# Full pre-norm block in raw Bass: two-head pipelined attention with split float32r scores, then top-1 MoE dispatch, expert FFN and combine

A Trainium2 kernel in raw Bass, reviewed for correctness before it was run.

## The reference

~~~python
import numpy as np
import jax
import jax.numpy as jnp
def _softmax(x, axis=-1):
    return jax.nn.softmax(x, axis=axis)
def _gelu(x):
    return jax.nn.gelu(x, approximate=True)
def _silu(x):
    return jax.nn.silu(x)
def _sigmoid(x):
    return jax.nn.sigmoid(x)
def _layernorm(x, axis=-1, eps=1e-05):
    m = jnp.mean(x, axis=axis, keepdims=True)
    v = jnp.var(x, axis=axis, keepdims=True)
    return (x - m) / jnp.sqrt(v + eps)
def _scatter_add(tgt, idx, src, axis=0):
    return tgt.at[idx].add(src)
def _segment_sum(src, seg, n):
    return jax.ops.segment_sum(src, seg, n)
kernel_name = 'mk_seq_preln_d1_jaxref_r8_a2981b'
def setup_inputs(seed: int=0):
    np.random.seed(seed)
    _w = jnp.asarray
    def _L0_attn_setup():
        import jax, jax.numpy as jnp
        import numpy as np
        D_K, D_MODEL, NUM_HEADS = (64, 128, 16)
        def _xavier(key, shape):
            fan_in, fan_out = (shape[-2], shape[-1])
            limit = float(np.sqrt(6.0 / (fan_in + fan_out)))
            return jax.random.uniform(key, shape, jnp.float32, -limit, limit)
        key = jax.random.key(seed)
        kx, kq, kk, kv, ko = jax.random.split(key, 5)
        x = jax.random.normal(kx, (2, 256, D_MODEL), dtype=jnp.float32)
        w_q = _xavier(kq, (NUM_HEADS, D_MODEL, D_K))
        w_k = _xavier(kk, (NUM_HEADS, D_MODEL, D_K))
        w_v = _xavier(kv, (NUM_HEADS, D_MODEL, D_K))
        w_o = _xavier(ko, (NUM_HEADS * D_K, D_MODEL))
        return {'x': x, 'w_q': w_q, 'w_k': w_k, 'w_v': w_v, 'w_o': w_o}
    _L0_attn_in = _L0_attn_setup()
    def _L0_ffn_setup():
        import math
        import jax, jax.numpy as jnp
        import numpy as np
        B, S, D, F, E = (8, 256, 128, 512, 8)
        CAPACITY_FACTOR = 1.0
        key = jax.random.key(seed)
        k1, k2, k3, k4 = jax.random.split(key, 4)
        x = jax.random.normal(k1, (B, S, D), dtype=jnp.float32)
        Wr = jax.random.normal(k2, (D, E), dtype=jnp.float32) * (1.0 / math.sqrt(D))
        W1 = jax.random.normal(k3, (E, D, F), dtype=jnp.float32) * (1.0 / math.sqrt(D))
        W2 = jax.random.normal(k4, (E, F, D), dtype=jnp.float32) * (1.0 / math.sqrt(F))
        return {'x': x, 'Wr': Wr, 'W1': W1, 'W2': W2}
    _L0_ffn_in = _L0_ffn_setup()
    _d = {'L0_attn_x': _L0_attn_in['x'], 'L0_attn_w_q': _L0_attn_in['w_q'], 'L0_attn_w_k': _L0_attn_in['w_k'], 'L0_attn_w_v': _L0_attn_in['w_v'], 'L0_attn_w_o': _L0_attn_in['w_o'], 'L0_ffn_Wr': _L0_ffn_in['Wr'], 'L0_ffn_W1': _L0_ffn_in['W1'], 'L0_ffn_W2': _L0_ffn_in['W2']}
    _x0 = _d['L0_attn_x']
    _d['L0_attn_x'] = jax.random.normal(jax.random.fold_in(jax.random.key(seed), 1), (4, 1024, 128), dtype=_x0.dtype)
    del _x0
    return _d
def reference(L0_attn_x, L0_attn_w_q, L0_attn_w_k, L0_attn_w_v, L0_attn_w_o, L0_ffn_Wr, L0_ffn_W1, L0_ffn_W2):
    def _L0_attn_ref(x, w_q, w_k, w_v, w_o):
        import jax, jax.numpy as jnp
        import numpy as np
        D_K, D_MODEL, NUM_HEADS = (64, 128, 16)
        def _xavier(key, shape):
            fan_in, fan_out = (shape[-2], shape[-1])
            limit = float(np.sqrt(6.0 / (fan_in + fan_out)))
            return jax.random.uniform(key, shape, jnp.float32, -limit, limit)
        scale = 1.0 / jnp.sqrt(jnp.asarray(D_K, dtype=jnp.float32))
        q = jnp.einsum('bsd,hdk->bhsk', x, w_q)
        k = jnp.einsum('bsd,hdk->bhsk', x, w_k)
        v = jnp.einsum('bsd,hdk->bhsk', x, w_v)
        scores = jnp.einsum('bhqk,bhmk->bhqm', q, k) * scale
        weights = jax.nn.softmax(scores, axis=-1)
        z = jnp.einsum('bhqm,bhmk->bhqk', weights, v)
        b, h, s, dk = z.shape
        z = jnp.transpose(z, (0, 2, 1, 3)).reshape(b, s, h * dk)
        z = jnp.einsum('bse,ed->bsd', z, w_o)
        return x + z
    def _L0_ffn_ref(x, Wr, W1, W2):
        import math
        import jax, jax.numpy as jnp
        import numpy as np
        B, S, D, F, E = (8, 256, 128, 512, 8)
        CAPACITY_FACTOR = 1.0
        b, s, d = x.shape
        t = b * s
        cap = max(math.ceil(t * CAPACITY_FACTOR / E), 1)
        xf = x.reshape(t, d)
        probs = jax.nn.softmax(xf.astype(jnp.float32) @ Wr, axis=-1)
        eidx = jnp.argmax(probs, axis=-1)
        p_tok = jnp.take_along_axis(probs, eidx[:, None], axis=1)[:, 0]
        onehot = jax.nn.one_hot(eidx, E, dtype=jnp.int32)
        rank_all = jnp.cumsum(onehot, axis=0) - onehot
        rank = jnp.take_along_axis(rank_all, eidx[:, None], axis=1)[:, 0]
        keep = rank < cap
        slot = jnp.where(keep, rank, cap)
        dispatch = jnp.zeros((E, cap + 1), dtype=jnp.int32).at[eidx, slot].set(jnp.arange(t, dtype=jnp.int32))
        valid = jnp.zeros((E, cap + 1), dtype=bool).at[eidx, slot].set(keep)
        dispatch = dispatch[:, :cap]
        valid = valid[:, :cap]
        xe = xf[dispatch]
        h = jnp.maximum(jnp.einsum('ecd,edf->ecf', xe, W1), 0.0)
        ye = jnp.einsum('ecf,efd->ecd', h, W2)
        pe = p_tok[dispatch]
        ye = ye * (pe * valid.astype(ye.dtype))[:, :, None]
        y = jnp.zeros((t, d), dtype=x.dtype).at[dispatch.reshape(-1)].add(ye.reshape(E * cap, d).astype(x.dtype))
        return y.reshape(b, s, d)
    x = L0_attn_x
    x = x + _L0_attn_ref(_layernorm(x, axis=-1), L0_attn_w_q, L0_attn_w_k, L0_attn_w_v, L0_attn_w_o)
    x = x + _L0_ffn_ref(_layernorm(x, axis=-1), L0_ffn_Wr, L0_ffn_W1, L0_ffn_W2)
    return x
_drawn_inputs = setup_inputs
def setup_inputs(seed=0):
    import zlib
    import numpy as np
    out = dict(_drawn_inputs(seed))
    spreads = {}
    factors = {}
    for name, (base, spread) in spreads.items():
        noise = np.random.default_rng([zlib.crc32(name.encode()), seed]).standard_normal(out[name].shape)
        drawn = base * np.exp(spread * noise) if base else spread * noise
        out[name] = jnp.asarray(drawn.astype(out[name].dtype))
    for name, factor in factors.items():
        out[name] = (out[name] * factor).astype(out[name].dtype)
    return out
~~~

## The kernel

A first version; none has passed the check yet.

The kernel computes the whole block on one core with hand-placed semaphores. It does layer norm, 16-head attention over pairs of heads in a software pipeline, the residual, a second norm, top-1 routing with capacity, the expert MLPs and the weighted combine. Scores use a high/low float32r split, and the row maximum is folded into the second matmul through eight mask rows. The next pair's projections and maxima run beside the current pair's exponentials, and the FFN buffers reuse the SBUF of the score operands. Tokens go to expert slots and back by indirect DMA.

~~~python
from contextlib import ExitStack
import concourse.bass as bass
from concourse import mybir
F32 = mybir.dt.float32
F32R = mybir.dt.float32r
I32 = mybir.dt.int32
U32 = mybir.dt.uint32
BF16 = mybir.dt.bfloat16
ALU = mybir.AluOpType
ACT = mybir.ActivationFunctionType
AX_X = mybir.AxisListType.X
P = 128
HALF = 512
EPS = 1e-5
QK_AT = {0: 0, 1: 1, 3: 2, 5: 3}
V_AT = {7: 0, 8: 1}
SUM_AT = {10: 0, 12: 1}
WO_AT = {17: 0, 21: 1}
C_AT = {23: 0, 29: 1}
RECIP_AT = {11 + n: divmod(n, 4) for n in range(8)}
MAX_AT = {4: 1, 5: 1, 6: 1, 7: 2, 8: 2, 9: 2, 10: 1, **{u: 1 for u in range(11, 19)},
          19: 2, 20: 1, 21: 2, 22: 1, 23: 2, 24: 1, 25: 2, 26: 1, 27: 2}
UNITS = 32
def max_units(u):
    first = sum(n for v, n in MAX_AT.items() if v < u)
    return range(first, first + MAX_AT.get(u, 0))
def block_kernel(nc, x_in, w_q, w_k, w_v, w_o, w_r, w_1, w_2, out):
    B, S, D = x_in.shape
    H, _, DK = w_q.shape
    E, _, F = w_1.shape
    T = B * S
    TT = T // P
    QT = S // P
    KT = S // P
    PAIRS = B * H // 2
    HP = H // 2
    CAP = -(-T // E)
    FC = F // P
    ST = CAP // P
    SCALE = 1.0 / float(DK) ** 0.5
    NB = 8
    KB = DK + NB
    RING = 4
    assert D == P and 2 * DK == P and 2 * HALF == S and QT == NB and CAP == HALF and PAIRS % 2 == 0
    assert sum(MAX_AT.values()) == UNITS == 4 * KT
    x_t = x_in.rearrange("b (n p) d -> b p n d", p=P)
    out_t = out.rearrange("b (n p) d -> b p n d", p=P)
    wq_d = w_q.rearrange("h d k -> d h k")
    wk_d = w_k.rearrange("h d k -> d h k")
    wv_d = w_v.rearrange("h d k -> d h k")
    wo_d = w_o.rearrange("(h p) d -> p h d", p=P)
    slots_d = nc.dram_tensor("tokens_by_slot", (E * CAP + T, D), F32, kind="Internal").ap()
    made_d = nc.dram_tensor("outputs_by_slot", (E * CAP, D), F32, kind="Internal").ap()
    with ExitStack() as ctx:
        def sb(name, shape, dt=F32):
            return ctx.enter_context(nc.sbuf_tensor(name, shape, dt))
        def sem(name):
            return ctx.enter_context(nc.semaphore(name))
        x2 = sb("x2", [P, TT * D])
        ring = sb("ring", [P, RING * 2 * S])
        ident = sb("ident", [P, P])
        upper = sb("upper", [P, P], BF16)
        ones_b = sb("ones_b", [P, P], BF16)
        zeros = sb("zeros", [P, S])
        stats = sb("stats", [P, 8 * QT])
        wr = sb("wr", [P, E])
        lg, ex, hot, cand, iota_e = (sb(n, [P, TT * E])[:, :].rearrange("p (t e) -> p t e", e=E)
                                     for n in ("logits", "shifted_logits", "one_hot", "candidate", "expert_no"))
        hot_b = sb("one_hot_b", [P, TT * E], BF16)
        cols = sb("routing_columns", [P, 11, TT])
        token_no = sb("token_no", [P, TT])
        scatter_at = sb("scatter_at", [P, TT], I32)
        gather_at = sb("gather_at", [P, TT], I32)
        with ExitStack() as later:
            def sb_later(name, shape):
                return later.enter_context(nc.sbuf_tensor(name, shape, F32))
            w1_sb = sb_later("w1", [P, E * F])
            w2_sb = sb_later("w2", [P, FC * E * D])
            xe = [sb_later(f"xe{i}", [P, HALF]) for i in range(2)]
            xeT = [sb_later(f"xeT{i}", [P, HALF]) for i in range(2)]
            rT = [sb_later(f"rT{i}", [P, FC * HALF]) for i in range(2)]
            ye = [sb_later(f"ye{i}", [P, HALF]) for i in range(2)]
        kA = [[sb(f"kA{i}{p}", [P, S], F32R) for p in range(2)] for i in range(2)]
        qA = [[sb(f"qA{i}{p}", [P, S], F32R) for p in range(2)] for i in range(2)]
        kB = [[sb(f"kB{i}{p}", [KB, S], F32R) for p in range(2)] for i in range(2)]
        qB = [[sb(f"qB{i}{p}", [KB, S], F32R) for p in range(2)] for i in range(2)]
        hT = sb("hT", [P, T])
        hTs = [sb(f"hTs{i}", [P, S]) for i in range(2)]
        wst = [sb(f"wst{i}", [P, 6 * DK]) for i in range(2)]
        wo = [sb(f"wo{i}", [P, D]) for i in range(2)]
        V = [sb(f"V{i}", [P, KT * P]) for i in range(2)]
        acc = [sb(f"acc{i}", [P, 2 * S]) for i in range(2)]
        zr = sb("zr", [P, S])
        zT = sb("zT", [P, S])
        rc = sb("rc", [P, S])
        mxp = [sb(f"mxp{p}", [P, QT, 2]) for p in range(2)]
        mxw = [sb(f"mxw{p}", [P, KB]) for p in range(2)]
        rowmask = sb("rowmask", [KB, S])
        ones = sb("ones", [P, DK])
        def P_tile(kt, p, half):
            at = ((kt % RING) * 2 + p) * S + half * HALF
            return ring[:, at:at + HALF]
        ps_s = [ctx.enter_context(nc.psum_tensor(f"ps_s{i}", [P, HALF], F32)) for i in range(2)]
        ps_m = [ctx.enter_context(nc.psum_tensor(f"ps_m{i}", [P, HALF], F32)) for i in range(2)]
        ps_z = [ctx.enter_context(nc.psum_tensor(f"ps_z{i}", [P, HALF], F32)) for i in range(2)]
        ps_x = [ctx.enter_context(nc.psum_tensor(f"ps_x{i}", [P, HALF], F32)) for i in range(2)]
        x_loaded = [sem(f"x_loaded{b}") for b in range(B)]
        w_loaded = [sem(f"w_loaded{i}") for i in range(2)]
        wo_loaded = [sem(f"wo_loaded{i}") for i in range(2)]
        wr_loaded = sem("wr_loaded")
        consts = sem("consts")
        dve_consts = sem("dve_consts")
        chain = sem("chain")
        centred = sem("centred")
        squared = sem("squared")
        var_ready = sem("var_ready")
        root_ready = sem("root_ready")
        h_ready = sem("h_ready")
        residual_ready = sem("residual_ready")
        h_turned = sem("h_turned")
        hT_ready = sem("hT_ready")
        qk_done = sem("qk_done")
        qk_cast = sem("qk_cast")
        qk_low = sem("qk_low")
        v_done = sem("v_done")
        v_copied = sem("v_copied")
        m_done = sem("m_done")
        maxed = sem("maxed")
        mx_ready = sem("mx_ready")
        c_done = sem("c_done")
        c_placed = sem("c_placed")
        scores_ready = sem("scores_ready")
        exp_done = sem("exp_done")
        pv_done = sem("pv_done")
        summed = sem("summed")
        sums_done = sem("sums_done")
        z_copied = sem("z_copied")
        recip_done = sem("recip_done")
        z_ready = sem("z_ready")
        wo_done = sem("wo_done")
        wo_added = sem("wo_added")
        zeroed = sem("zeroed")
        w1_loaded = sem("w1_loaded")
        w2_loaded = sem("w2_loaded")
        h2T_ready = sem("h2T_ready")
        h2_turned = sem("h2_turned")
        logits_done = sem("logits_done")
        shifted = sem("shifted")
        route_exp = sem("route_exp")
        onehot_ready = sem("onehot_ready")
        ranks_done = sem("ranks_done")
        index_ready = sem("index_ready")
        scattered = sem("scattered")
        xe_loaded = [sem(f"xe_loaded{i}") for i in range(2)]
        xe_turned = sem("xe_turned")
        xeT_ready = sem("xeT_ready")
        up_done = sem("up_done")
        relu_done = sem("relu_done")
        down_done = sem("down_done")
        ye_copied = sem("ye_copied")
        ye_stored = sem("ye_stored")
        gathered = sem("gathered")
        out_ready = sem("out_ready")
        stored = sem("stored")
        def h_tok(b):
            return ring[:, b * S:(b + 1) * S]
        h2T = ring[:, T:2 * T]
        square = ring[:, T:T + S]
        yg = ring[:, T:2 * T]
        block = ctx.enter_context(nc.Block())
        PAIR_LOOP = (PAIRS - 2) // 2
        @block.sync
        def _(sp):
            for b in range(B):
                sp.dma_start(x2[:, b * S:(b + 1) * S].rearrange("p (n d) -> p n d", d=D),
                             x_t[b]).then_inc(x_loaded[b], 16)
            sp.dma_start(wr[:, :], w_r).then_inc(wr_loaded, 16)
            def load_weights(j, par):
                hp, b = j % HP, j // HP
                view = wst[par][:, 0:4 * DK].rearrange("p (h t k) -> p h t k", h=2, t=2)
                sp.wait_ge(hT_ready, 2 * b + 2)
                sp.dma_start(view[:, :, 0, :], wq_d[:, bass.ds(2 * hp, 2), :]).then_inc(w_loaded[par], 16)
                sp.dma_start(view[:, :, 1, :], wk_d[:, bass.ds(2 * hp, 2), :]).then_inc(w_loaded[par], 16)
                sp.dma_start(wst[par][:, 4 * DK:6 * DK].rearrange("p (h k) -> p h k", h=2),
                             wv_d[:, bass.ds(2 * hp, 2), :]).then_inc(w_loaded[par], 16)
                sp.dma_start(hTs[par][:, :], hT[:, bass.ds(b * S, S)]).then_inc(w_loaded[par], 16)
            def load_wo(j, par):
                sp.dma_start(wo[par][:, :].rearrange("p (o d) -> p o d", o=1),
                             wo_d[:, bass.ds(j % HP, 1), :]).then_inc(wo_loaded[par], 16)
            def loads(j, par):
                sp.wait_ge(v_done, 2 * j - 2)
                load_weights(j, par)
                sp.wait_ge(wo_done, 2 * j - 2)
                load_wo(j, par)
            for j in range(2):
                load_weights(j, j)
                load_wo(j, j)
            sp.wait_ge(dve_consts, 4)
            for n in range(E * CAP // S):
                sp.dma_start(slots_d[n * S:(n + 1) * S, :].rearrange("(p n) d -> p (n d)", p=P),
                             zeros[:, :]).then_inc(zeroed, 16)
            with sp.Fori(0, PAIR_LOOP) as i:
                for q in range(2):
                    loads(2 * i + 2 + q, q)
            sp.wait_ge(scores_ready, UNITS * PAIRS)
            sp.dma_start(w1_sb[:, :].rearrange("p (e f) -> p e f", e=E),
                         w_1.rearrange("e d f -> d e f")).then_inc(w1_loaded, 16)
            for c in range(FC):
                sp.dma_start(w2_sb[:, c * E * D:(c + 1) * E * D].rearrange("p (e d) -> p e d", e=E),
                             w_2.rearrange("e (c p) d -> c p e d", p=P)[c]).then_inc(w2_loaded, 16)
            def store_made(e):
                sp.wait_ge(ye_copied, e + 1)
                sp.dma_start(made_d[e * CAP:(e + 1) * CAP, :].rearrange("(n p) d -> p n d", p=P),
                             ye[e % 2][:, :].rearrange("p (n d) -> p n d", d=D)).then_inc(ye_stored, 16)
            sp.wait_ge(scattered, 16 * TT)
            for e in range(E):
                if e >= 2:
                    sp.wait_ge(xe_turned, e - 1)
                sp.dma_start(xe[e % 2][:, :].rearrange("p (n d) -> p n d", d=D),
                             slots_d[e * CAP:(e + 1) * CAP, :].rearrange("(n p) d -> p n d", p=P)
                             ).then_inc(xe_loaded[e % 2], 16)
                if e >= 2:
                    store_made(e - 2)
            store_made(E - 2)
            store_made(E - 1)
            for b in range(B):
                sp.wait_ge(out_ready, QT * (b + 1))
                sp.dma_start(out_t[b], x2[:, b * S:(b + 1) * S].rearrange("p (n d) -> p n d", d=D)
                             ).then_inc(stored, 16)
            sp.wait_ge(stored, 16 * B)
        @block.gpsimd
        def _(pool):
            pool.wait_ge(dve_consts, 3)
            pool.affine_select(out=ident[:, :], in_=ident[:, :], compare_op=ALU.is_equal, fill=0.0,
                               base=0, pattern=[[-1, P]], channel_multiplier=1).then_inc(consts, 1)
            pool.affine_select(out=rowmask[:, :].rearrange("p (t q) -> p t q", q=P),
                               in_=rowmask[:, :].rearrange("p (t q) -> p t q", q=P),
                               compare_op=ALU.is_equal, fill=0.0, base=-DK,
                               pattern=[[-1, NB], [0, P]], channel_multiplier=1).then_inc(consts, 1)
            pool.affine_select(out=upper[:, :], in_=upper[:, :], compare_op=ALU.is_gt, fill=0.0,
                               base=0, pattern=[[1, P]], channel_multiplier=-1).then_inc(consts, 1)
            pool.iota(token_no[:, :], pattern=[[P, TT]], base=0, channel_multiplier=1,
                      allow_small_or_imprecise_dtypes=True).then_inc(consts, 1)
            pool.iota(iota_e, pattern=[[0, TT], [1, E]], base=0, channel_multiplier=0,
                      allow_small_or_imprecise_dtypes=True).then_inc(consts, 1)
            for b in range(B):
                pool.wait_ge(h_ready, b + 1)
                pool.tensor_tensor(x2[:, b * S:(b + 1) * S], x2[:, b * S:(b + 1) * S], h_tok(b),
                                   ALU.add).then_inc(residual_ready, 1)
            def add_up(j, par):
                for kt in range(1, KT):
                    for p in range(2):
                        a = acc[par][:, p * S:(p + 1) * S]
                        n = 2 * (kt - 1) + p
                        pool.wait_ge(exp_done, UNITS * j + 4 * kt + 3 + p)
                        if kt > 1:
                            pool.wait_ge(summed, 14 * j + n - 1)
                        before = a if kt > 1 else ring[:, p * S:(p + 1) * S]
                        now = ring[:, ((kt % RING) * 2 + p) * S:((kt % RING) * 2 + p + 1) * S]
                        pool.tensor_tensor(a, before, now, ALU.add).then_inc(summed, 1)
            add_up(0, 0)
            with pool.Fori(0, PAIR_LOOP) as i:
                for q in range(2):
                    add_up(2 * i + 1 + q, (1 + q) % 2)
            add_up(PAIRS - 1, (PAIRS - 1) % 2)
            pool.wait_ge(index_ready, 1)
            pool.wait_ge(zeroed, 16 * (E * CAP // S))
            for t in range(TT):
                pool.indirect_dma_start(
                    out=slots_d, out_offset=bass.IndirectOffsetOnAxis(ap=scatter_at[:, t:t + 1].bitcast(U32), axis=0),
                    in_=ring[:, t * D:(t + 1) * D], in_offset=None,
                ).then_inc(scattered, 16)
            pool.wait_ge(ye_stored, 16 * E)
            pool.wait_ge(logits_done, 1)
            for t in range(TT):
                pool.indirect_dma_start(
                    out=yg[:, t * D:(t + 1) * D], out_offset=None, in_=made_d,
                    in_offset=bass.IndirectOffsetOnAxis(ap=gather_at[:, t:t + 1].bitcast(U32), axis=0),
                ).then_inc(gathered, 16)
        @block.scalar
        def _(act):
            def squares_and_root(n):
                act.wait_ge(centred, n + 1)
                act.activation(square, h_tok(n % B), ACT.Square).then_inc(squared, 1)
                act.wait_ge(var_ready, n + 1)
                act.activation(stats[:, 3 * QT:4 * QT], stats[:, 2 * QT:3 * QT], ACT.Sqrt).then_inc(root_ready, 1)
            def copy_turned(n, into, done, turned):
                act.wait_ge(turned, n + 1)
                act.activation(into[:, n * HALF:(n + 1) * HALF], ps_x[n % 2][:, :], ACT.Copy).then_inc(done, 1)
            for b in range(B):
                squares_and_root(b)
                copy_turned(2 * b, hT, hT_ready, h_turned)
                copy_turned(2 * b + 1, hT, hT_ready, h_turned)
            def cast_qk(j, par, use):
                p, half = divmod(use, 2)
                c = slice(half * HALF, (half + 1) * HALF)
                b = ps_x[use % 2]
                act.wait_ge(qk_done, 4 * j + use + 1)
                act.activation(qA[par][p][0:DK, c], b[0:DK, :], ACT.Copy)
                act.activation(kA[par][p][DK:P, c], b[DK:P, :], ACT.Copy)
                act.activation(qA[par][p][DK:P, c], b[0:DK, :], ACT.Copy)
                act.activation(kB[par][p][0:DK, c], b[DK:P, :], ACT.Copy).then_inc(qk_cast, 1)
            def copy_v(j, par, half):
                act.wait_ge(v_done, 2 * j + half + 1)
                act.activation(V[par][:, half * HALF:(half + 1) * HALF], ps_x[half][:, :],
                               ACT.Copy).then_inc(v_copied, 1)
            def copy_z(j, half):
                act.wait_ge(pv_done, 2 * KT * (j + 1) - 1 + half)
                act.activation(zr[:, half * HALF:(half + 1) * HALF], ps_z[half][:, :], ACT.Copy).then_inc(z_copied, 1)
            def unit(j, u, first):
                kt, half, p = u // 4, (u // 2) % 2, u % 2
                if not (first and kt < RING):
                    was = kt - RING if kt >= RING else kt - RING + KT
                    back = j if kt >= RING else j - 1
                    if p == 0:
                        act.wait_ge(pv_done, 2 * KT * back + 2 * was + half + 1)
                    if half == 0:
                        act.wait_ge(summed, 14 * back + 2 * (max(was, 1) - 1) + p + 1)
                act.wait_ge(scores_ready, UNITS * j + u + 1)
                act.activation(P_tile(kt, p, half), ps_s[u % 2][:, :], ACT.Exp, scale=SCALE).then_inc(exp_done, 1)
            def pair(j, par, first=False, last=False):
                for u in range(UNITS):
                    unit(j, u, first)
                    if not last and u in QK_AT:
                        cast_qk(j + 1, 1 - par, QK_AT[u])
                    if not last and u in V_AT:
                        copy_v(j + 1, 1 - par, V_AT[u])
                    if not first and u in (2, 4):
                        copy_z(j - 1, u // 2 - 1)
            for use in range(4):
                cast_qk(0, 0, use)
            for half in range(2):
                copy_v(0, 0, half)
            act.wait_ge(residual_ready, B)
            pair(0, 0, first=True)
            with act.Fori(0, PAIR_LOOP) as i:
                for q in range(2):
                    pair(2 * i + 1 + q, (1 + q) % 2)
            pair(PAIRS - 1, (PAIRS - 1) % 2, last=True)
            for half in range(2):
                copy_z(PAIRS - 1, half)
            for b in range(B):
                squares_and_root(B + b)
            for n in range(2 * B):
                copy_turned(n, h2T, h2T_ready, h2_turned)
            act.wait_ge(shifted, 1)
            act.activation(ex, ex, ACT.Exp).then_inc(route_exp, 1)
            def copy_made(e):
                act.wait_ge(down_done, e + 1)
                if e >= 2:
                    act.wait_ge(ye_stored, 16 * (e - 1))
                act.activation(ye[e % 2][:, :], ps_z[e % 2][:, :], ACT.Copy).then_inc(ye_copied, 1)
            for e in range(E):
                act.wait_ge(xe_turned, e + 1)
                if e >= 2:
                    act.wait_ge(up_done, FC * (e - 1))
                act.activation(xeT[e % 2][:, :], ps_x[e % 2][:, :], ACT.Copy).then_inc(xeT_ready, 1)
                if e >= 1:
                    copy_made(e - 1)
            copy_made(E - 1)
        @block.vector
        def _(dve):
            dve.memset(ident[:, :], 1.0).then_inc(dve_consts, 1)
            dve.memset(rowmask[:, :], 1.0).then_inc(dve_consts, 1)
            dve.memset(upper[:, :], 1.0).then_inc(dve_consts, 1)
            dve.memset(zeros[:, :], 0.0).then_inc(dve_consts, 1)
            dve.memset(ones[:, :], 1.0).then_inc(dve_consts, 1)
            dve.memset(ones_b[:, :], 1.0).then_inc(dve_consts, 1)
            for p in range(2):
                dve.memset(mxw[p][:, :], 0.0).then_inc(dve_consts, 1)
                for i in range(2):
                    dve.memset(kB[i][p][DK:KB, :].bitcast(F32), -1.0).then_inc(dve_consts, 1)
            steps = [0]
            def then(ins):
                steps[0] += 1
                ins.then_inc(chain, 1)
                dve.wait_ge(chain, steps[0])
            def stat(k):
                return stats[:, k * QT:(k + 1) * QT]
            def norm(n, b):
                x3 = x2[:, b * S:(b + 1) * S].rearrange("p (t d) -> p t d", d=D)
                h3 = h_tok(b).rearrange("p (t d) -> p t d", d=D)
                def wide(a):
                    return a.rearrange("p (t o) -> p t o", o=1).to_broadcast([P, QT, D])
                then(dve.tensor_reduce(stat(0), x3, AX_X, ALU.add))
                then(dve.tensor_scalar(stat(1), stat(0), 1.0 / D, None, ALU.mult))
                dve.tensor_tensor(h3, x3, wide(stat(1)), ALU.subtract).then_inc(centred, 1)
                dve.wait_ge(squared, n + 1)
                then(dve.tensor_reduce(stat(0), square.rearrange("p (t d) -> p t d", d=D), AX_X, ALU.add))
                dve.tensor_scalar(stat(2), stat(0), 1.0 / D, EPS, ALU.mult, ALU.add).then_inc(var_ready, 1)
                dve.wait_ge(root_ready, n + 1)
                then(dve.reciprocal(stat(4), stat(3)))
                then(dve.tensor_tensor(stat(5), stat(4), stat(4), ALU.mult))
                then(dve.tensor_tensor(stat(6), stat(5), stat(2), ALU.mult))
                then(dve.tensor_scalar(stat(5), stat(6), -0.5, 1.5, ALU.mult, ALU.add))
                then(dve.tensor_tensor(stat(7), stat(5), stat(4), ALU.mult))
                dve.tensor_tensor(h3, h3, wide(stat(7)), ALU.mult).then_inc(h_ready, 1)
            for b in range(B):
                dve.wait_ge(x_loaded[b], 16)
                norm(b, b)
            def low_qk(j, par, use):
                p, half = divmod(use, 2)
                c = slice(half * HALF, (half + 1) * HALF)
                b = ps_x[use % 2]
                dve.wait_ge(qk_cast, 4 * j + use + 1)
                dve.tensor_tensor(qB[par][p][0:DK, c], b[0:DK, :], qA[par][p][0:DK, c].bitcast(F32), ALU.subtract)
                dve.tensor_tensor(kA[par][p][0:DK, c], b[DK:P, :], kA[par][p][DK:P, c].bitcast(F32),
                                  ALU.subtract).then_inc(qk_low, 1)
            def reduce_max(j, m):
                p, qt, kh = m // 16, (m // 2) % 8, m % 2
                dve.wait_ge(m_done, UNITS * j + m + 1)
                dve.tensor_reduce(mxp[p][:, qt, kh:kh + 1], ps_m[m % 2][:, :], AX_X, ALU.max).then_inc(maxed, 1)
                if m % 16 == 15:
                    dve.wait_ge(maxed, UNITS * j + m + 1)
                    dve.tensor_reduce(mxw[p][:, DK:KB], mxp[p][:, :, :], AX_X, ALU.max).then_inc(mx_ready, 1)
            def place_max(j, par, p):
                dve.wait_ge(c_done, 2 * j + p + 1)
                rows = ps_x[p][DK:KB, 0:P].rearrange("r (o q) -> r o q", o=1).to_broadcast([NB, QT, P])
                dve.tensor_tensor(qB[par][p][DK:KB, :].rearrange("r (t q) -> r t q", q=P), rows,
                                  rowmask[DK:KB, :].rearrange("r (t q) -> r t q", q=P), ALU.mult).then_inc(c_placed, 1)
            def recip(j, half, quarter):
                c = half * HALF + quarter * P
                if quarter == 0:
                    dve.wait_ge(sums_done, 2 * j + half + 1)
                dve.reciprocal(rc[:, c:c + P], ps_x[half][:, quarter * P:(quarter + 1) * P]).then_inc(recip_done, 1)
                if quarter == 3:
                    dve.wait_ge(recip_done, 8 * j + 4 * half + 4)
                    dve.wait_ge(z_copied, 2 * j + half + 1)
                    d = slice(half * HALF, (half + 1) * HALF)
                    dve.tensor_tensor(zT[:, d], zr[:, d], rc[:, d], ALU.mult).then_inc(z_ready, 1)
            def add_wo(j, g):
                dve.wait_ge(wo_done, 2 * j + g + 1)
                at = x2[:, bass.ds((j // HP) * S + g * HALF, HALF)]
                dve.tensor_tensor(at, ps_x[g][:, :], at, ALU.add).then_inc(wo_added, 1)
            def pair(j, par, first=False, last=False):
                for u in range(UNITS):
                    if not last:
                        for m in max_units(u):
                            reduce_max(j + 1, m)
                        if u in QK_AT:
                            low_qk(j + 1, 1 - par, QK_AT[u])
                    if not first:
                        if u in RECIP_AT:
                            recip(j - 1, *RECIP_AT[u])
                        if u in WO_AT:
                            add_wo(j - 1, WO_AT[u])
                    if not last and u in C_AT:
                        place_max(j + 1, 1 - par, C_AT[u])
            for use in range(4):
                low_qk(0, 0, use)
            for m in range(UNITS):
                reduce_max(0, m)
            for p in range(2):
                place_max(0, 0, p)
            dve.wait_ge(residual_ready, B)
            pair(0, 0, first=True)
            with dve.Fori(0, PAIR_LOOP) as i:
                for q in range(2):
                    pair(2 * i + 1 + q, (1 + q) % 2)
            pair(PAIRS - 1, (PAIRS - 1) % 2, last=True)
            for n in range(8):
                recip(PAIRS - 1, *divmod(n, 4))
            for g in range(2):
                add_wo(PAIRS - 1, g)
            dve.wait_ge(wo_added, 2 * PAIRS)
            for b in range(B):
                norm(B + b, b)
            def wide(a):
                return a.rearrange("p (t o) -> p t o", o=1).to_broadcast([P, TT, E])
            top, total, prob, first_e, rank, keep, slot, a_, b_, c_, w_ = (cols[:, k, :] for k in range(11))
            dve.wait_ge(logits_done, 1)
            dve.wait_ge(consts, 5)
            then(dve.tensor_copy(lg, ps_m[0][:, 0:TT * E].rearrange("p (t e) -> p t e", e=E)))
            then(dve.tensor_reduce(top, lg, AX_X, ALU.max))
            dve.tensor_tensor(ex, lg, wide(top), ALU.subtract).then_inc(shifted, 1)
            then(dve.tensor_tensor(hot, lg, wide(top), ALU.is_equal))
            then(dve.scalar_tensor_tensor(out=cand, in0=hot, scalar=-float(E), in1=iota_e, op0=ALU.mult, op1=ALU.add))
            then(dve.tensor_reduce(first_e, cand, AX_X, ALU.min))
            then(dve.tensor_tensor(hot, cand, wide(first_e), ALU.is_equal))
            dve.tensor_copy(hot_b[:, :].rearrange("p (t e) -> p t e", e=E), hot).then_inc(onehot_ready, 1)
            dve.wait_ge(route_exp, 1)
            then(dve.tensor_reduce(total, ex, AX_X, ALU.add))
            then(dve.reciprocal(prob, total))
            dve.wait_ge(ranks_done, 1)
            then(dve.tensor_tensor(ex, hot, ps_m[1][:, 0:TT * E].rearrange("p (t e) -> p t e", e=E), ALU.mult))
            then(dve.tensor_reduce(rank, ex, AX_X, ALU.add))
            then(dve.tensor_scalar(keep, rank, float(CAP), None, ALU.is_lt))
            then(dve.tensor_tensor(w_, keep, prob, ALU.mult))
            then(dve.tensor_scalar(a_, first_e, float(E), float(CAP), ALU.add, ALU.mult))
            then(dve.tensor_tensor(slot, a_, rank, ALU.add))
            then(dve.tensor_tensor(b_, slot, token_no[:, :], ALU.subtract))
            then(dve.tensor_scalar(a_, b_, -float(E * CAP), None, ALU.add))
            then(dve.tensor_tensor(b_, a_, keep, ALU.mult))
            then(dve.tensor_tensor(a_, b_, token_no[:, :], ALU.add))
            then(dve.tensor_scalar(c_, a_, float(E * CAP), None, ALU.add))
            then(dve.tensor_copy(scatter_at[:, :], c_))
            dve.tensor_scalar(gather_at[:, :], c_, float(E * CAP - 1), None, ALU.min).then_inc(index_ready, 1)
            for e in range(E):
                if e >= 2:
                    dve.wait_ge(down_done, e - 1)
                for c in range(FC):
                    n = e * FC + c
                    dve.wait_ge(up_done, n + 1)
                    dve.tensor_scalar(rT[e % 2][:, c * HALF:(c + 1) * HALF], ps_s[n % 2][:, :], 0.0, None,
                                      ALU.max).then_inc(relu_done, 1)
            for t in range(TT):
                dve.wait_ge(gathered, 16 * TT)
                at = x2[:, t * D:(t + 1) * D]
                dve.scalar_tensor_tensor(out=at, in0=yg[:, t * D:(t + 1) * D], scalar=w_[:, t:t + 1], in1=at,
                                         op0=ALU.mult, op1=ALU.add).then_inc(out_ready, 1)
        @block.tensor
        def _(pe):
            pe.wait_ge(consts, 5)
            pe.wait_ge(dve_consts, 12)
            for b in range(B):
                pe.wait_ge(h_ready, b + 1)
                for g in range(2):
                    n = 2 * b + g
                    if n >= 2:
                        pe.wait_ge(hT_ready, n - 1)
                    for i in range(4):
                        t = 4 * g + i
                        mm = pe.transpose(ps_x[g][:, i * P:(i + 1) * P], h_tok(b)[:, t * D:(t + 1) * D], ident[:, :])
                    mm.then_inc(h_turned, 1)
            def project_qk(j, par, use, bank_free):
                p, half = divmod(use, 2)
                if use == 0:
                    pe.wait_ge(w_loaded[par], 64 * (j // 2) + 64)
                bank_free()
                pe.matmul(ps_x[use % 2][:, :], wst[par][:, p * P:(p + 1) * P],
                          hTs[par][:, half * HALF:(half + 1) * HALF], start=True, stop=True).then_inc(qk_done, 1)
            def project_v(j, par, half):
                pe.wait_ge(qk_low, 4 * j + 3 + half)
                for i in range(4):
                    t = 4 * half + i
                    mm = pe.matmul(ps_x[half][:, i * P:(i + 1) * P], hTs[par][:, t * P:(t + 1) * P],
                                   wst[par][:, 4 * DK:6 * DK], start=True, stop=True)
                mm.then_inc(v_done, 1)
            def max_scores(j, par, m):
                p, qt, kh = m // 16, (m // 2) % 8, m % 2
                pe.wait_ge(qk_low, 4 * j + 2 * p + 2)
                if not (isinstance(j, int) and j == 0 and m < 2):
                    pe.wait_ge(maxed, UNITS * j + m - 1)
                pe.matmul(ps_m[m % 2][:, :], qA[par][p][:, qt * P:(qt + 1) * P],
                          kA[par][p][:, kh * HALF:(kh + 1) * HALF], start=True, stop=True).then_inc(m_done, 1)
            def turn_max(j, p, bank_free):
                pe.wait_ge(mx_ready, 2 * j + p + 1)
                bank_free()
                pe.transpose(ps_x[p][0:KB, 0:P], mxw[p][:, :], ident[:, :]).then_inc(c_done, 1)
            def scores(j, par, u):
                kt, half, p = u // 4, (u // 2) % 2, u % 2
                if u < 2:
                    pe.wait_ge(c_placed, 2 * j + u + 1)
                if not (isinstance(j, int) and j == 0 and u < 2):
                    pe.wait_ge(exp_done, UNITS * j + u - 1)
                c = slice(half * HALF, (half + 1) * HALF)
                k = slice(kt * P, (kt + 1) * P)
                pe.matmul(ps_s[u % 2][:, :], kA[par][p][:, k], qA[par][p][:, c], start=True, stop=False)
                pe.matmul(ps_s[u % 2][:, :], kB[par][p][:, k], qB[par][p][:, c], start=False,
                          stop=True).then_inc(scores_ready, 1)
            def values(j, par, kt, half, first=False):
                if kt == 0:
                    pe.wait_ge(v_copied, 2 * j + 2)
                    if not first:
                        pe.wait_ge(z_copied, 2 * j - 1 + half)
                pe.wait_ge(exp_done, UNITS * j + 4 * kt + 2 * half + 2)
                for p in range(2):
                    mm = pe.matmul(ps_z[half][p * DK:(p + 1) * DK, :],
                                   V[par][:, kt * P + p * DK:kt * P + (p + 1) * DK], P_tile(kt, p, half),
                                   start=(kt == 0), stop=(kt == KT - 1))
                mm.then_inc(pv_done, 1)
            def softmax_sums(j, par, half, bank_free):
                pe.wait_ge(summed, 14 * j + 14)
                bank_free()
                for p in range(2):
                    at = p * S + half * HALF
                    mm = pe.matmul(ps_x[half][p * DK:(p + 1) * DK, :], ones[:, :], acc[par][:, at:at + HALF],
                                   start=True, stop=True)
                mm.then_inc(sums_done, 1)
            def project_out(j, par, g):
                pe.wait_ge(wo_loaded[par], 16 * (j // 2) + 16)
                pe.wait_ge(z_ready, 2 * j + g + 1)
                for i in range(4):
                    t = 4 * g + i
                    mm = pe.matmul(ps_x[g][:, i * P:(i + 1) * P], zT[:, t * P:(t + 1) * P], wo[par][:, :],
                                   start=True, stop=True)
                mm.then_inc(wo_done, 1)
            def pair(j, par, first=False, last=False):
                nxt = 1 - par
                for u in range(UNITS):
                    kt, odd = u // 4, u % 4
                    scores(j, par, u)
                    ms = list(max_units(u)) if not last else []
                    for m in ms[:1]:
                        max_scores(j + 1, nxt, m)
                    if odd in (1, 3) and (kt > 0 or not first):
                        half = odd // 2
                        if kt > 0:
                            values(j, par, kt - 1, half, first)
                        else:
                            values(j - 1, nxt, KT - 1, half)
                    if not last and u in QK_AT:
                        use = QK_AT[u]
                        def free():
                            if use < 2:
                                pe.wait_ge(c_placed, 2 * j + use + 1)
                            else:
                                pe.wait_ge(qk_low, 4 * (j + 1) + use - 1)
                        project_qk(j + 1, nxt, use, free)
                    if not last and u in V_AT:
                        project_v(j + 1, nxt, V_AT[u])
                    if not first and u in SUM_AT:
                        half = SUM_AT[u]
                        if last:
                            softmax_sums(j - 1, nxt, half, lambda: pe.wait_ge(c_placed, 2 * j + half + 1))
                        else:
                            softmax_sums(j - 1, nxt, half, lambda: pe.wait_ge(v_copied, 2 * (j + 1) + half + 1))
                    if not first and u in WO_AT:
                        project_out(j - 1, nxt, WO_AT[u])
                    if not last and u in C_AT:
                        p = C_AT[u]
                        if first:
                            turn_max(j + 1, p, lambda: pe.wait_ge(v_copied, 2 * (j + 1) + p + 1))
                        else:
                            turn_max(j + 1, p, lambda: pe.wait_ge(wo_added, 2 * (j - 1) + p + 1))
                    for m in ms[1:]:
                        max_scores(j + 1, nxt, m)
            for use in range(4):
                project_qk(0, 0, use, (lambda: pe.wait_ge(hT_ready, 2 * B)) if use < 2
                           else (lambda: pe.wait_ge(qk_low, use - 1)))
            for half in range(2):
                project_v(0, 0, half)
            for m in range(UNITS):
                max_scores(0, 0, m)
            for p in range(2):
                turn_max(0, p, lambda: pe.wait_ge(v_copied, p + 1))
            pair(0, 0, first=True)
            with pe.Fori(0, PAIR_LOOP) as i:
                for q in range(2):
                    pair(2 * i + 1 + q, (1 + q) % 2)
            last = PAIRS - 1
            pair(last, last % 2, last=True)
            for half in range(2):
                values(last, last % 2, KT - 1, half)
            for half in range(2):
                softmax_sums(last, last % 2, half, lambda: pe.wait_ge(wo_added, 2 * last - 1 + half))
            for g in range(2):
                project_out(last, last % 2, g)
            pe.wait_ge(wo_added, 2 * PAIRS)
            for n in range(2 * B):
                pe.wait_ge(h_ready, B + n // 2 + 1)
                if n >= 2:
                    pe.wait_ge(h2T_ready, n - 1)
                for i in range(4):
                    t = 4 * n + i
                    mm = pe.transpose(ps_x[n % 2][:, i * P:(i + 1) * P], ring[:, t * D:(t + 1) * D], ident[:, :])
                mm.then_inc(h2_turned, 1)
            pe.wait_ge(wr_loaded, 16)
            pe.wait_ge(h2T_ready, 2 * B)
            for t in range(TT):
                mm = pe.matmul(ps_m[0][:, t * E:(t + 1) * E], h2T[:, t * P:(t + 1) * P], wr[:, :],
                               start=True, stop=True)
            mm.then_inc(logits_done, 1)
            pe.wait_ge(onehot_ready, 1)
            for t in range(TT - 1):
                left = TT - 1 - t
                pe.matmul(ps_m[1][:, (t + 1) * E:TT * E].rearrange("p (t e) -> p t e", e=E), ones_b[:, :],
                               hot_b[:, t * E:(t + 1) * E].rearrange("p (o e) -> p o e", o=1).to_broadcast([P, left, E]),
                          start=(t == 0), stop=False, skip_group_check=True)
            pe.matmul(ps_m[1][:, 0:TT * E], upper[:, :], hot_b[:, :], start=False, stop=True,
                      skip_group_check=True).then_inc(ranks_done, 1)
            def turn_tokens(e):
                pe.wait_ge(xe_loaded[e % 2], 16 * (e // 2 + 1))
                if e >= 2:
                    pe.wait_ge(xeT_ready, e - 1)
                for i in range(ST):
                    mm = pe.transpose(ps_x[e % 2][:, i * P:(i + 1) * P], xe[e % 2][:, i * D:(i + 1) * D],
                                      ident[:, :])
                mm.then_inc(xe_turned, 1)
            def down(e):
                if e >= 2:
                    pe.wait_ge(ye_copied, e - 1)
                pe.wait_ge(relu_done, FC * (e + 1))
                for st in range(ST):
                    for c in range(FC):
                        mm = pe.matmul(ps_z[e % 2][:, st * P:(st + 1) * P],
                                       rT[e % 2][:, c * HALF + st * P:c * HALF + (st + 1) * P],
                                       w2_sb[:, (c * E + e) * D:(c * E + e + 1) * D], start=(c == 0), stop=(c == FC - 1))
                mm.then_inc(down_done, 1)
            pe.wait_ge(w1_loaded, 16)
            pe.wait_ge(w2_loaded, 16 * FC)
            turn_tokens(0)
            for e in range(E):
                if e + 1 < E:
                    turn_tokens(e + 1)
                pe.wait_ge(xeT_ready, e + 1)
                for c in range(FC):
                    n = e * FC + c
                    if n >= 2:
                        pe.wait_ge(relu_done, n - 1)
                    pe.matmul(ps_s[n % 2][:, :], w1_sb[:, e * F + c * P:e * F + (c + 1) * P],
                              xeT[e % 2][:, :], start=True, stop=True).then_inc(up_done, 1)
                if e >= 1:
                    down(e - 1)
            down(E - 1)
_INS = ["L0_attn_x", "L0_attn_w_q", "L0_attn_w_k", "L0_attn_w_v", "L0_attn_w_o", "L0_ffn_Wr", "L0_ffn_W1", "L0_ffn_W2"]
def kernel(**inputs):
    import numpy as _np
    import concourse.bacc as _bacc
    from concourse import mybir as _mybir
    from concourse.bass_utils import run_bass_kernel_spmd as _run
    nc = _bacc.Bacc("TRN2", target_bir_lowering=False, num_devices=1)
    arrays, args = {}, []
    for name in _INS:
        a = _np.ascontiguousarray(inputs[name])
        arrays[f"in_{name}"] = a
        args.append(nc.dram_tensor(f"in_{name}", a.shape, _mybir.dt.from_np(a.dtype), kind="ExternalInput").ap())
    shape = inputs["L0_attn_x"].shape
    args.append(nc.dram_tensor("out_0", shape, _mybir.dt.float32, kind="ExternalOutput").ap())
    block_kernel(nc, *args)
    r = _run(nc, [arrays], core_ids=[0])
    return r.results[0]["out_0"]
~~~

## The check

The check is the build for the chip, then a run in the instruction-level simulator with its race detector on. The run must end, and the outputs must be finite and agree with the reference within bounds. The ways it can end:

A. it passes
B. a data race: two accesses to the same memory (SBUF, PSUM or DRAM) that nothing orders, a PSUM bank conflict among them
C. a semaphore race: a wait that different increments can meet, or an increment or clear that is not ordered with a wait and can change what the wait sees
D. deadlock or hang: instructions wait on each other for ever, whether the build finds the cycle, the simulator stops, or the run times out
E. NaN or inf turns up in an output or on the way
F. wrong values: finite, but they differ from the reference by more than the check allows
G. a read of memory that was never written or still holds another tile's data, or an access out of bounds
H. the build refuses the kernel: no space, an operand or instruction that the hardware rules do not allow, or a check of the builder such as low-precision accumulation
I. the chip stops the program with an error

## The review, before the run

**Space.** The attention layout needs about 194 KiB per partition. The `later` tensors take 60 KiB and lie over `kA`, `qA`, `kB` and three quarters of `qB`. Every first write there follows `sp.wait_ge(scores_ready, UNITS * PAIRS)` in SP order or through a chain from it. PSUM holds exactly eight banks.

**`ps_x`, per pair and bank.**
- The order is projections, V, sums, output projection, turned maximum.
- Each reuse waits for the last reader: `c_placed`, `qk_low`, `v_copied`, `z_ready`, `wo_added`. The first and last pairs have their own variants. Safe.

**`ps_s`, `ps_m`, `ps_z`.** `exp_done >= 32j+u-1`, `maxed >= 32j+m-1` and `z_copied >= 2j-1+half` each name the previous user of the bank. Safe.

**Ring of four.**
- PV of (kt, half) is count 16j+2kt+half+1, and the add of (kt, p) is 14j+2(kt-1)+p+1.
- `unit` waits for both, and `max(was,1)` covers slot 0, which the kt=1 add reads. Safe.

**Single buffers.** `zr`, `zT`, `acc`, `mxw` and the running `x2` have no direct WAR wait. Each is ordered through PE's in-order stream and a later wait, such as `turn_max` on `wo_added`. Safe.

**Deadlock.**
- `MAX_AT` sums to 32. Maximum 15 falls at u=16 for the turn at 23, and maximum 31 at u=27 for the turn at 29.
- `load_weights` for pair j+1 needs only work that ends at u=21 of pair j-1.
- The expert loop's SP, PE and ACT waits also close without a cycle.

**Weight loads.** `w_loaded[par]` gains 64 per load and `wo_loaded[par]` 16. The next load of a parity starts only after PE has consumed the previous one. `x_loaded` is one per batch and `xe_loaded` one per parity. `zeroed`, `w2_loaded`, `scattered`, `gathered` and `stored` are waited on only at their totals. Safe.

**Store semaphore: `ye_stored`.** All eight expert stores increment one semaphore, and ACT waits at values in between: `act.wait_ge(ye_stored, 16 * (e - 1))`.
- At e=2 the wait is for 16, meaning store 0 has finished reading `ye[0]`.
- SP issues store 1 as soon as `ye_copied` reaches 2, which `copy_made(1)` raises before ACT reaches this wait.
- As far as these lines show, SP never waits for store 0 before issuing store 1, so both can be in flight.
- If both are, store 1 may contribute engine completions to the 16 while store 0 still reads `ye[0]`. ACT then overwrites it.
- The same would hold at e=3 to 7 wherever stores e-2 and e-1 are open together, with 16(e-1) between them.

The Trainium skill's DMA page says that issue on one queue does not order completion, and asks for one semaphore per in-flight slot. The loads follow that with `xe_loaded[e % 2]`; the stores do not. Simulated time probably finishes store 0 first, so values would likely be right, but no `ye_stored` wait on SP orders it. This place deserves the least trust. A parity pair `ye_stored[e % 2]`, waited at 16*(e//2), would close it; the pool would wait for 64 on each.

**Routing.**
- `first_e` is argmax-8, and ties go to the lowest index.
- The rank matmuls start once at t=0. Columns 0:8 have clear written-bits and are overwritten by the `upper` matmul.
- Dropped tokens scatter to rows 4096+token and gather row 4095 with weight 0. Scatter indices are unique, and all are in range.

**Uninitialised reads.** `mxw` and rows 64:72 of `kB` are memset, `qB` rows 64:72 come from `place_max`, and empty slots are zeroed. None found.

**Numerics.** Only the low·low product is missing from the scores, and the maximum needs only to be close. Routing flips are unlikely.

**Build.** Small doubts remain over the `.bitcast(F32)` memset into a float32r operand and the many register-valued waits.

A 0.19, B 0.06, C 0.55, D 0.03, E 0.01, F 0.04, G 0.02, H 0.09, I 0.01

Forecast: C.

## The result

The version failed with a semaphore race.

~~~text
SemaphoreRace: Activation (I-1609) waits for semaphore $160 ye_stored >= 96, which can be met by SP (I-191) (incremented it to 96) and also by SP (I-193) (incremented it to 112): on hardware the wait may pass after either.
~~~

## The repair

A later version passed the same check. Against the failing version:

~~~diff
--- before.py
+++ after.py
@@ -158,7 +158,7 @@
         relu_done = sem("relu_done")
         down_done = sem("down_done")
         ye_copied = sem("ye_copied")
-        ye_stored = sem("ye_stored")
+        ye_stored = [sem(f"ye_stored{i}") for i in range(2)]
         gathered = sem("gathered")
         out_ready = sem("out_ready")
         stored = sem("stored")
@@ -211,7 +211,7 @@
             def store_made(e):
                 sp.wait_ge(ye_copied, e + 1)
                 sp.dma_start(made_d[e * CAP:(e + 1) * CAP, :].rearrange("(n p) d -> p n d", p=P),
-                             ye[e % 2][:, :].rearrange("p (n d) -> p n d", d=D)).then_inc(ye_stored, 16)
+                             ye[e % 2][:, :].rearrange("p (n d) -> p n d", d=D)).then_inc(ye_stored[e % 2], 16)
             sp.wait_ge(scattered, 16 * TT)
             for e in range(E):
                 if e >= 2:
@@ -270,7 +270,8 @@
                     out=slots_d, out_offset=bass.IndirectOffsetOnAxis(ap=scatter_at[:, t:t + 1].bitcast(U32), axis=0),
                     in_=ring[:, t * D:(t + 1) * D], in_offset=None,
                 ).then_inc(scattered, 16)
-            pool.wait_ge(ye_stored, 16 * E)
+            for n in range(2):
+                pool.wait_ge(ye_stored[n], 16 * (E // 2))
             pool.wait_ge(logits_done, 1)
             for t in range(TT):
                 pool.indirect_dma_start(
@@ -348,7 +349,7 @@
             def copy_made(e):
                 act.wait_ge(down_done, e + 1)
                 if e >= 2:
-                    act.wait_ge(ye_stored, 16 * (e - 1))
+                    act.wait_ge(ye_stored[e % 2], 16 * (e // 2))
                 act.activation(ye[e % 2][:, :], ps_z[e % 2][:, :], ACT.Copy).then_inc(ye_copied, 1)
             for e in range(E):
                 act.wait_ge(xe_turned, e + 1)
~~~

## Why

**The fault.** All eight expert stores raise one semaphore. In `store_made` the DMA ends in `.then_inc(ye_stored, 16)`, and in `copy_made` ScalarE waits for values on the way up: `act.wait_ge(ye_stored, 16 * (e - 1))`. That wait protects `ye[e % 2]`, which store e-2 reads and the next line overwrites.

**The arithmetic of the message.** The value 96 is 16 * 6, so the waiter is `copy_made(7)`. It is meant to wait for stores 0 to 5. The increment to 96 is the sixth, which is store 5. The increment to 112 is the seventh, which is store 6.

**The order of events.**
1. ScalarE runs `copy_made(5)` and raises `ye_copied` to 6.
2. SP, in its last loop trip (e = 7), runs `store_made(5)`. Its `sp.wait_ge(ye_copied, e + 1)` asks for 6, so it issues the store that reads `ye[1]`.
3. ScalarE runs `copy_made(6)` and raises `ye_copied` to 7.
4. SP runs `store_made(E - 2)`, which asks for 7, and issues store 6. Nothing on SP waits for store 5 to finish.
5. ScalarE reaches `copy_made(7)` and waits for 96, with stores 5 and 6 possibly both in flight on that semaphore.

Each store adds up to 16 as its parts finish, so a count of 96 does not identify which store finished. The wait can pass on contributions from store 6 while store 5 still reads `ye[1]`. Store 7 is not a candidate, because it needs `ye_copied` at 8, which `copy_made(7)` raises after the wait.

By the code, at e = 2 to 6 too store e-1 may be issued before the wait that means store e-2, but there store e-1 comes behind an `xe` load that SP queued after store e-2 and that PE waited for. The message names only the wait for 96. Why that one was reported is not settled by the evidence.

**The repair.** `ye_stored` becomes two semaphores, one for each buffer.
- The store raises `ye_stored[e % 2]`.
- ScalarE waits on `ye_stored[e % 2]` for `16 * (e // 2)`. At e = 7 this is 48 on the odd semaphore, which stores 1, 3 and 5 make up.
- The next increment of that semaphore is store 7, which comes after the waiting copy. Store 3 likewise follows `copy_made(3)`, which waited for store 1, and store 5 follows `copy_made(5)`, which waited for store 3. So at each wait at most one unfinished store can raise the semaphore.

The hunk that makes the list, the hunk that changes the increment and the hunk that changes the ScalarE wait do the work together. The gpsimd hunk only follows from the split. The old `pool.wait_ge(ye_stored, 16 * E)` waited for the full total, 128, which no proper subset of the stores could reach. The new form asks for 64 on each, four stores apiece, and means the same.

This is a cure and not a silencing: stores 5 and 6 may still overlap, but the wait now identifies the store that reads the buffer to be overwritten. The later version passed the same check. The diff has no lines unrelated to this fault.

## On a chip

It can do harm: the Trainium skill's page on DMA bandwidth and descriptors says that engines of one DMA finish independently and that two DMAs in flight on one semaphore can meet a wait before the earlier one is done, with stale data observed in one trn2 program. Here ScalarE could overwrite `ye[1]` while store 5 reads it, so some of expert 5's rows in `made_d` could hold expert 7's values. Whether the timing ever lines up in this kernel is not run.

## The review in hindsight

The forecast C was right, and the review named the cause. The deciding step was to ask which stores can be open at the wait: "SP never waits for store 0 before issuing store 1, so both can be in flight." The contrast with `xe_loaded[e % 2]` then showed what was missing, and the parity pair it proposed, including 64 on each for the pool, is the repair that passed.

It worked the case out at e = 2 and carried it to "e=3 to 7". The tool named the wait for 96, which is e = 7, so the general statement covers the reported case.

One step is a little loose: "SP issues store 1 as soon as `ye_copied` reaches 2". Inside the loop SP first waits on `xe_turned` and issues an `xe` load.

The remark that values "would likely be right" is not shown by any run.

## What to carry to other kernels

When several DMAs raise one semaphore and some engine waits for a value below the total, ask whether the next DMA can be issued before that wait passes. If it can, and nothing orders it after the DMAs that the wait counts, the count does not say which DMA finished. Give each buffer slot its own semaphore and check that the slot's next DMA is issued only after the wait; on a shared one, check that the wait asks for the total of every DMA that can have been issued by then, or that the DMAs it does not count are issued only after the counted ones are known to be complete. Apply the same test to stores out of a double buffer as to loads into it.
